# A change to a kernel

A Trainium2 kernel in Tile for eight cores. Each change is traced through the code before it is run; then its result is given, and at the end why.

## The inputs

From the reference program:

~~~python
kernel_name = 'mk_adj_ffn_d1_adj_r2_f63699'
~~~

The reference program's inputs, by name, type and shape, before any split over the cores:

~~~text
x: bfloat16 [16, 512, 128]
adj: bfloat16 [16, 512, 512]
L0_gnn_Wq: bfloat16 [128, 128]
L0_gnn_Wk: bfloat16 [128, 128]
L0_gnn_Wv: bfloat16 [128, 128]
L0_gnn_Wo: bfloat16 [128, 128]
L0_gnn_bo: bfloat16 [128]
L0_ffn_router_w: bfloat16 [8, 128]
L0_ffn_w1: bfloat16 [8, 341, 128]
L0_ffn_w2: bfloat16 [8, 128, 341]
L0_ffn_w3: bfloat16 [8, 341, 128]
~~~

## The kernel

This version passes the check below. Lines that stand in the diff are not repeated here, as marked.

~~~python
from concourse import mybir
from concourse.libnrt import PhysicalAddress, get_dma_mask_from_physical, logical_to_physical_core_id
from concourse.masks import make_identity
BF = mybir.dt.bfloat16
F32 = mybir.dt.float32
U32 = mybir.dt.uint32
ALU = mybir.AluOpType
ACT = mybir.ActivationFunctionType
AX = mybir.AxisListType
SH = ("core_a", "core_b", "hbm")
GROUPS = [list(range(8))]
H = 341
# ... lines 13 to 18 stand in the diff
        "x": (SH, None, None),
        "adj": (SH, None, None),
        "L0_ffn_w1": (SH, None, None),
        "L0_ffn_w2": (SH, None, None),
        "L0_ffn_w3": (SH, None, None),
    }
def kernel(tc, ins, outs):
# ... lines 26 to 36 stand in the diff
        rw = cp.tile([8, 128], BF, name="rw")
        bo_b = cp.tile([128, 128], BF, name="bo_b")
        adj_sb = cp.tile([128, 2, 4, 512], BF, name="adj_sb")
# ... lines 40 to 51 stand in the diff
            w = ins["L0_ffn_" + n]
            SP.dma_start(out=w13[:, i, 0:2], in_=w[0, 0:256].rearrange("(k p) c -> p k c", p=128))
            SP.dma_start(out=w13[0:85, i, 2], in_=w[0, 256:341])
        SP.dma_start(out=w2n[:], in_=ins["L0_ffn_w2"][0])
        SP.dma_start(out=wn[:, 3], in_=ins["L0_gnn_Wo"][:, :])
        SP.dma_start(out=rw[:], in_=ins["L0_ffn_router_w"][:, :])
# ... lines 58 to 118 stand in the diff
            for g in range(2):
                PE.transpose(
                    pw4[:, g * 128 : g * 128 + 128], wo_pad[:, g].rearrange("p h d -> p (h d)"), ident[:]
                )
# ... lines 123 to 129 stand in the diff
            for t in range(4):
# ... lines 131 to 227 stand in the diff
                    pd[:, t * 4 : t * 4 + 4], ob[:, t * 128 : t * 128 + 128], sel4[:], start=(t == 0), stop=(t == 3)
                )
            rf = wp.tile([128, 16], F32, name="rf", tag="rf")
            rd = wp.tile([128, 16, 32], BF, name="rd", tag="rd")
            V.reciprocal(rf[:], pd[:, 0:16])
            V.tensor_copy(rd[:], rf[:].rearrange("p (a o) -> p a o", o=1).to_broadcast([128, 16, 32]))
            for t in range(4):
                PE.matmul(
                    pd[:, 512 + t * 128 : 512 + t * 128 + 128],
                    rd[:, t * 4 : t * 4 + 4].rearrange("p h j -> p (h j)"),
                    ident[:],
                    start=(t == 0),
                    stop=(t == 3),
                )
# ... lines 242 to 248 stand in the diff
                for g in range(2):
                    PE.matmul(
                        p[:, t * 128 : t * 128 + 128],
                        oT[b, g][:, t * 128 : t * 128 + 128],
                        woT[:, g],
                        start=(n == 0),
# ... lines 255 to 303 stand in the diff
            V.tensor_tensor(
                gates[:, b], m1[:], z2[:].rearrange("p (t o) -> p t o", o=1).to_broadcast([128, 4, 8]), ALU.mult
# ... lines 306 to 312 stand in the diff
            SP.dma_start(
                out=gb[:, b],
# ... lines 315 to 360 stand in the diff
                    cc.wait_entry_barrier(synchronizes=[every[:, b, 1:8]])
                    inc = 0
                    for r in range(1, 8):
                        ph = logical_to_physical_core_id(arm.logical + r, arm.node_id_4, trn_type="TRN2")
                        inc += bin(get_dma_mask_from_physical(ph, root)).count("1")
                    cc.wait_inc(recv, inc, acquire=[every[:, b, 1:8]])
            SP.dma_start(
# ... lines 368 to 391 stand in the diff
~~~

## The check

Each version is built for the chip and then run in the instruction-level simulator with its race detector on. The run must end, and the outputs must be finite and agree with the reference within bounds. A version can fail by a data race, a semaphore race, a deadlock, NaN or inf, wrong values, a read of memory that it has not written, or a refusal by the build. The simulator fills memory that was never written with NaN and refuses most reads of bytes that still belong to an earlier tile. Tile gives a tile its slot at its first write; tiles of one tag take their slots in the order in which the code first writes them, while other ready work may be reordered; a deadlock over slots is found when the kernel is built. The race detector takes semaphore waits and drains, with what follows from them, as order. Queue order serves between TensorE's matmuls and transposes, except in the row-tile case below; on another engine it does not order a compute instruction's write after an earlier compute instruction's read, whatever the distance. It also counts as data races, when nothing orders them, two engines on one PSUM bank and 32-partition quadrant, reads included; two matmuls from different row tiles of one tiling mode into one bank and quadrant; and two Pool instructions in which different Q7 cores both read or both write the same 16 partitions, the cores being counted from each operand's start partition. A wait on an engine's compute instruction covers its earlier compute instructions. Most reads of SBUF or PSUM bytes last written under another tensor's name are refused, padding included.

## Change 1, to the kernel above

~~~diff
--- before.py
+++ after.py
@@ -13,6 +13,8 @@
 KT = [(0, 128), (128, 128), (256, 85)]
 W3O = 342
 W2O = 684
+SIG = 2.0**-59
+LSIG = 40.8956838
 WC = 1068
 def input_shard_spec():
     return {
@@ -26,11 +28,13 @@
     nc = tc.nc
     x, adj, out = ins["x"], ins["adj"], outs[0]
     V, S, G, PE, SP = nc.vector, nc.scalar, nc.gpsimd, nc.tensor, nc.sync
+    ET = mybir.EngineType
     with (
         tc.sbuf_pool(name="const", bufs=1) as cp,
         tc.sbuf_pool(name="work", bufs=3) as wp,
         tc.psum_pool(name="ps", bufs=3) as ps,
         tc.psum_pool(name="acc", bufs=2) as pa,
+        tc.manual_schedule(engines={ET.PE, ET.Activation, ET.DVE, ET.Pool}),
     ):
         x_sb = cp.tile([128, 2, 4, 128], BF, name="x_sb")
         wn = cp.tile([128, 4, 128], BF, name="wn")
@@ -40,12 +44,43 @@
         w13 = cp.tile([128, 2, 3, 128], BF, name="w13")
         w2n = cp.tile([128, H], BF, name="w2n")
         warm = cp.tile([128, 1], F32, name="warm")
+        ident = cp.tile([128, 128], BF, name="ident")
+        identf = cp.tile([128, 128], F32, name="identf")
+        mhalf = cp.tile([128, 4], F32, name="mhalf")
+        eps6 = cp.tile([128, 1], F32, name="eps6")
+        epsl = cp.tile([128, 1], F32, name="epsl")
+        sel4 = cp.tile([128, 4], BF, name="sel4")
+        krow = cp.tile([128, 1], F32, name="krow")
+        iota8i = cp.tile([128, 8], mybir.dt.int32, name="iota8i")
+        iota8 = cp.tile([128, 8], F32, name="iota8")
+        wqT = cp.tile([128, 2, 4, 32], BF, name="wqT")
+        wkT = cp.tile([128, 2, 4, 32], BF, name="wkT")
+        wvT = cp.tile([128, 128], BF, name="wvT")
+        wo_pad = cp.tile([128, 2, 4, 32], BF, name="wo_pad")
+        woT = cp.tile([128, 2, 128], BF, name="woT")
+        rwT = cp.tile([128, 8], F32, name="rwT")
+        wown = cp.tile([128, WC], BF, name="wown")
+        wall = cp.tile([128, 8, WC], BF, name="wall")
+        qT = cp.tile([128, 2, 2, 512], BF, name="qT")
+        kT = cp.tile([128, 2, 2, 512], BF, name="kT")
+        vp = cp.tile([128, 2, 4, 8, 32], BF, name="vp")
+        adjT = cp.tile([128, 2, 4, 512], BF, name="adjT")
+        nmT = cp.tile([128, 2, 512], BF, name="nmT")
+        x2 = cp.tile([128, 2, 4, 128], F32, name="x2")
+        xb = cp.tile([128, 2, 4, 128], F32, name="xb")
+        xn2T = cp.tile([128, 2, 512], BF, name="xn2T")
+        gd = nc.dram_tensor("gd", [2, 8, 4, 128], BF)
+        gb = cp.tile([128, 2, 4096], BF, name="gb")
+        gates = cp.tile([128, 2, 4, 8], BF, name="gates")
+        ys = cp.tile([128, 2, 512], BF, name="ys")
+        every = cp.tile([128, 2, 8, 512], BF, name="every")
         V.memset(warm[:], 0.0)
+        S.dma_start(out=wn[:, 0], in_=ins["L0_gnn_Wq"][:, :])
+        SP.dma_start(out=x_sb[:, 0], in_=x[0].rearrange("(p t) c -> p t c", t=4))
+        S.dma_start(out=wn[:, 1], in_=ins["L0_gnn_Wk"][:, :])
+        SP.dma_start(out=adj_sb[:, 0], in_=adj[0].rearrange("(p t) k -> p t k", t=4))
         S.activation(warm[:], warm[:], ACT.Exp)
-        SP.dma_start(out=x_sb[:, 0], in_=x[0].rearrange("(p t) c -> p t c", t=4))
-        for i, n in enumerate(["Wq", "Wk", "Wv"]):
-            S.dma_start(out=wn[:, i], in_=ins["L0_gnn_" + n][:, :])
-        SP.dma_start(out=adj_sb[:, 0], in_=adj[0].rearrange("(p t) k -> p t k", t=4))
+        SP.dma_start(out=wn[:, 2], in_=ins["L0_gnn_Wv"][:, :])
         SP.dma_start(out=x_sb[:, 1], in_=x[1].rearrange("(p t) c -> p t c", t=4))
         SP.dma_start(out=adj_sb[:, 1], in_=adj[1].rearrange("(p t) k -> p t k", t=4))
         for i, n in enumerate(["w1", "w3"]):
@@ -58,61 +93,58 @@
         SP.dma_start(
             out=bo_b[:], in_=ins["L0_gnn_bo"][:].rearrange("(o c) -> o c", o=1).to_broadcast([128, 128])
         )
-        ident = cp.tile([128, 128], BF, name="ident")
         make_identity(nc, ident[:])
-        identf = cp.tile([128, 128], F32, name="identf")
+        G.memset(mhalf[:], -0.5)
+        G.memset(eps6[:], 1e-6)
+        G.memset(epsl[:], 1e-6 * SIG)
+        V.memset(wqT[:], 0.0)
+        V.memset(wkT[:], 0.0)
+        V.memset(vp[:, 0], 0.0)
+        V.memset(vp[:, 0, :, :, 16:17], 1.0)
+        V.memset(nmT[:], 0.0)
+        i32 = ident[:].rearrange("p (h j) -> p h j", j=32)[:, :, 16]
         V.tensor_copy(identf[:], ident[:])
-        mhalf = cp.tile([128, 4], F32, name="mhalf")
-        G.memset(mhalf[:], -0.5)
-        eps6 = cp.tile([128, 1], F32, name="eps6")
-        G.memset(eps6[:], 1e-6)
-        sel4 = cp.tile([128, 4], BF, name="sel4")
-        V.tensor_copy(sel4[:], ident[:].rearrange("p (h j) -> p h j", j=32)[:, :, 16])
-        krow = cp.tile([128, 1], F32, name="krow")
-        V.tensor_reduce(krow[:], ident[:].rearrange("p (h j) -> p h j", j=32)[:, :, 16], AX.X, ALU.add)
-        iota8i = cp.tile([128, 8], mybir.dt.int32, name="iota8i")
-        G.iota(iota8i[:], pattern=[[1, 8]], base=0, channel_multiplier=0)
-        iota8 = cp.tile([128, 8], F32, name="iota8")
-        G.tensor_copy(iota8[:], iota8i[:])
+        V.tensor_copy(sel4[:], i32)
+        V.tensor_reduce(krow[:], i32, AX.X, ALU.add)
+        def late_consts():
+            G.memset(vp[:, 1], 0.0)
+            G.memset(vp[:, 1, :, :, 16:17], 1.0)
+            G.memset(wo_pad[:], 0.0)
+            G.memset(wown[:, 341:342], 0.0)
+            G.memset(wown[:, 683:684], 0.0)
+            G.memset(wown[:, W2O + 256 : W2O + 384], 0.0)
+            G.iota(iota8i[:], pattern=[[1, 8]], base=0, channel_multiplier=0)
+            G.tensor_copy(iota8[:], iota8i[:])
         def psb(dt=F32, name="big"):
             n = 1024 if dt == F32 else 2048
             return ps.tile([128, n], dt, name=name, tag="big")
-        wqT = cp.tile([128, 2, 4, 32], BF, name="wqT")
-        wkT = cp.tile([128, 2, 4, 32], BF, name="wkT")
-        wvT = cp.tile([128, 128], BF, name="wvT")
-        G.memset(wqT[:], 0.0)
-        G.memset(wkT[:], 0.0)
-        pw = psb(BF, "pw")
-        for i in range(3):
-            PE.transpose(pw[:, i * 128 : i * 128 + 128], wn[:, i], ident[:])
-        V.tensor_scalar(
-            wqT[:, :, :, 0:16], pw[:, 0:128].rearrange("p (g h d) -> p g h d", g=2, d=16), 0.25, None, ALU.mult
-        )
-        V.tensor_copy(wkT[:, :, :, 0:16], pw[:, 128:256].rearrange("p (g h d) -> p g h d", g=2, d=16))
-        V.tensor_copy(wvT[:], pw[:, 256:384])
-        wo_pad = cp.tile([128, 2, 4, 32], BF, name="wo_pad")
-        woT = cp.tile([128, 2, 128], BF, name="woT")
-        rwT = cp.tile([128, 8], F32, name="rwT")
-        G.memset(wo_pad[:], 0.0)
-        wown = cp.tile([128, WC], BF, name="wown")
-        wall = cp.tile([128, 8, WC], BF, name="wall")
-        G.memset(wown[:], 0.0)
-        def prep_ffn():
+        def prep_qkv():
+            pw = psb(BF, "pw")
+            for i in range(2):
+                PE.transpose(pw[:, i * 128 : i * 128 + 128], wn[:, i], ident[:])
+            S.activation(
+                wqT[:, :, :, 0:16], pw[:, 0:128].rearrange("p (g h d) -> p g h d", g=2, d=16), ACT.Copy, scale=0.25
+            )
+            S.copy(wkT[:, :, :, 0:16], pw[:, 128:256].rearrange("p (g h d) -> p g h d", g=2, d=16))
+        def prep_v():
+            pw = psb(BF, "pwv")
+            PE.transpose(pw[:, 0:128], wn[:, 2], ident[:])
+            S.copy(wvT[:], pw[:, 0:128])
+        def prep_w13():
             pw2 = psb(BF, "pw2")
             for i in range(2):
                 for k, (o, n) in enumerate(KT):
                     PE.transpose(pw2[:, i * 342 + o : i * 342 + o + n], w13[0:n, i, k], ident[0:n, 0:n])
-            V.tensor_copy(wown[:, 0:341], pw2[:, 0:341])
-            V.tensor_copy(wown[:, 342:683], pw2[:, 342:683])
+            V.tensor_copy(
+                wown[:, 0:684].rearrange("p (a n) -> p a n", a=2)[:, :, 0:341],
+                pw2[:, 0:684].rearrange("p (a n) -> p a n", a=2)[:, :, 0:341],
+            )
+        def prep_w2():
             pw3 = psb(BF, "pw3")
             for k, (o, n) in enumerate(KT):
                 PE.transpose(pw3[0:n, k * 128 : k * 128 + 128], w2n[:, o : o + n], ident[:])
             V.tensor_copy(wown[:, W2O : W2O + 256], pw3[:, 0:256])
             V.tensor_copy(wown[0:85, W2O + 256 : W2O + 384], pw3[0:85, 256:384])
-            with tc.collective(replica_groups=GROUPS, shared_outs=[wall[:]], sems=1) as cc:
-                (recv,) = cc.sems
-                inc = cc.remote_dma_broadcast_einops(wall[:], wown[:], remote_sem=recv, repeat="R p f -> S p R f")
-                cc.wait_inc(recv, inc, acquire=[wall[:]])
         def prep_wo():
             V.tensor_copy(wo_pad[:, :, :, 0:16], wn[:, 3].rearrange("p (g h d) -> p g h d", g=2, d=16))
             pw4 = psb(BF, "pw4")
@@ -123,7 +155,7 @@
             PE.transpose(pw4[:, 256:264], rw[:], ident[0:8, 0:8])
             V.tensor_copy(woT[:], pw4[:, 0:256].rearrange("p (g c) -> p g c", g=2))
             V.tensor_copy(rwT[:], pw4[:, 256:264])
-        def layernorm(src, xn, tag):
+        def ln_stats(src, tag):
             st = wp.tile([128, 4, 6], F32, name="st" + tag, tag="st")
             mv = wp.tile([128, 4, 2], F32, name="mv" + tag, tag="mv")
             rs = wp.tile([128, 4], F32, name="rs" + tag, tag="rs")
@@ -131,97 +163,210 @@
                 V.bn_stats(st[:, t], src[:, t])
             for t in range(4):
                 V.bn_aggr(mv[:, t], st[:, t])
+            return mv, rs
+        def ln_rstd(mv, rs):
             G.tensor_scalar(rs[:], mv[:, :, 1], 1e-5, None, ALU.add)
             G.tensor_tensor(rs[:], rs[:], mhalf[:], ALU.pow)
+        def ln_apply(src, xn, mv, rs):
             for t in range(4):
                 V.tensor_scalar(xn[:, t], src[:, t], mv[:, t, 0:1], rs[:, t : t + 1], ALU.subtract, ALU.mult)
-        qT = cp.tile([128, 2, 2, 512], BF, name="qT")
-        kT = cp.tile([128, 2, 2, 512], BF, name="kT")
-        vp = cp.tile([128, 2, 4, 8, 32], BF, name="vp")
-        G.memset(vp[:], 0.0)
-        G.memset(vp[:, :, :, :, 16:17], 1.0)
-        adjT = cp.tile([128, 2, 4, 512], BF, name="adjT")
-        x2 = cp.tile([128, 2, 4, 128], F32, name="x2")
-        xn2T = cp.tile([128, 2, 512], BF, name="xn2T")
-        gd = nc.dram_tensor("gd", [2, 8, 4, 128], BF)
-        gb = cp.tile([128, 2, 4096], BF, name="gb")
-        gates = cp.tile([128, 2, 4, 8], BF, name="gates")
-        def qkv(b):
-            xnT = wp.tile([128, 512], BF, name="xnT")
-            xn = wp.tile([128, 4, 128], BF, name="xn", tag="xn")
-            layernorm(x_sb[:, b], xn, "a%d" % b)
+        xnT = {}
+        def ln1(b):
+            xnT[b] = wp.tile([128, 512], BF, name="xnT", tag="xnT", bufs=2)
+            xn = wp.tile([128, 4, 128], BF, name="xn", tag="xn", bufs=2)
+            mv, rs = ln_stats(x_sb[:, b], "a%d" % b)
+            ln_rstd(mv, rs)
+            return xn, mv, rs
+        def ln1b(b, a):
+            xn, mv, rs = a
+            ln_apply(x_sb[:, b], xn, mv, rs)
             pt = psb(BF, "pt")
             for t in range(4):
                 PE.transpose(pt[:, t * 128 : t * 128 + 128], xn[:, t], ident[:])
-            V.tensor_copy(xnT[:], pt[:, 0:512])
-            for g in range(2):
-                p = psb(F32, "pqk")
-                PE.matmul(p[:, 0:512], wqT[:, g].rearrange("p h d -> p (h d)"), xnT[:], start=True, stop=True)
-                PE.matmul(p[:, 512:1024], wkT[:, g].rearrange("p h d -> p (h d)"), xnT[:], start=True, stop=True)
+            V.tensor_copy(xnT[b][:], pt[:, 0:512])
+        def qk(b, g):
+            p = psb(F32, "pqk")
+            PE.matmul(p[:, 0:512], wqT[:, g].rearrange("p h d -> p (h d)"), xnT[b][:], start=True, stop=True)
+            PE.matmul(p[:, 512:1024], wkT[:, g].rearrange("p h d -> p (h d)"), xnT[b][:], start=True, stop=True)
+            if b == 0:
+                S.copy(qT[:, g, b], p[:, 0:512])
+            else:
+                V.tensor_tensor(qT[:, g, b], p[:, 0:512], nmT[:, g], ALU.add)
+            V.tensor_scalar(kT[:, g, b], p[:, 512:1024], krow[:], None, ALU.add)
+        def vproj(b):
+            p = psb(F32, "pv")
+            for t in range(4):
+                PE.matmul(
+                    p[:, t * 128 : t * 128 + 128], xnT[b][:, t * 128 : t * 128 + 128], wvT[:], start=(t == 0), stop=(t == 3)
+                )
+            V.tensor_copy(vp[:, b, :, :, 0:16], p[:, 0:512].rearrange("p (t h d) -> p t h d", t=4, d=16))
+        def adj_prep(b, half, eng):
+            p = psb(BF, "padj")
+            for kk in range(2):
+                kt = half * 2 + kk
+                for qt in range(4):
+                    PE.transpose(
+                        p[:, (kk * 4 + qt) * 128 : (kk * 4 + qt) * 128 + 128],
+                        adj_sb[:, b, qt].rearrange("p (k t) -> p t k", t=4)[:, kt],
+                        ident[:],
+                    )
+            d = adjT[:, b, half * 2 : half * 2 + 2].rearrange("p a q -> p (a q)")
+            if eng is S:
+                S.activation(d, p[:, 0:1024], ACT.Identity, bias=epsl[:], scale=SIG)
+            else:
+                V.tensor_scalar(d, p[:, 0:1024], 1e-6, SIG, ALU.add, ALU.mult)
+        def score_flag():
+            pg = psb(F32, "pgram")
+            for i, w in enumerate((wqT, wkT)):
+                for g in range(2):
+                    m = w[:, g].rearrange("p h d -> p (h d)")
+                    PE.matmul(
+                        pg[:, (i * 2 + g) * 128 : (i * 2 + g) * 128 + 128], m, m, start=(i + g == 0), stop=(i + g == 2)
+                    )
+            rr = cp.tile([128, 4], F32, name="rr")
+            for h in range(4):
+                V.tensor_reduce(
+                    rr[h * 32 : h * 32 + 32, :],
+                    pg[h * 32 : h * 32 + 32, 0:512].rearrange("p (a n) -> p a n", a=4)[:, :, h * 32 : h * 32 + 32],
+                    AX.X,
+                    ALU.add,
+                    apply_absolute_value=True,
+                )
+            for i in range(4):
+                PE.matmul(
+                    pg[0:1, 512 + i * 128 : 640 + i * 128], rr[:, i : i + 1], identf[:], start=(i == 0), stop=(i == 3)
+                )
+            r2 = cp.tile([1, 2], F32, name="r2")
+            fl = cp.tile([1, 1], mybir.dt.int32, name="fl")
+            V.tensor_reduce(r2[:], pg[0:1, 512:1024].rearrange("p (a n) -> p a n", a=2), AX.X, ALU.max)
+            V.tensor_scalar(fl[:], r2[:, 0:1], r2[:, 1:2], 0.0615, ALU.mult, ALU.is_gt)
+            rv = nc.values_load(
+                fl[:],
+                engines=(ET.PE, ET.Activation, ET.DVE),
+                min_val=0,
+                max_val=1,
+                skip_runtime_bounds_check_because="the comparison writes 0 or 1",
+            )
+            return rv
+        def true_max():
+            for b in range(2):
                 if b == 0:
-                    S.copy(qT[:, g, b], p[:, 0:512])
+                    q_, k_ = qT[:, :, 0], kT[:, :, 0]
                 else:
-                    V.tensor_copy(qT[:, g, b], p[:, 0:512])
-                V.tensor_scalar(kT[:, g, b], p[:, 512:1024], krow[:], None, ALU.add)
-            p = psb(F32, "pv")
-            for t in range(4):
-                PE.matmul(
-                    p[:, t * 128 : t * 128 + 128], xnT[:, t * 128 : t * 128 + 128], wvT[:], start=(t == 0), stop=(t == 3)
-                )
-            V.tensor_copy(vp[:, b, :, :, 0:16], p[:, 0:512].rearrange("p (t h d) -> p t h d", t=4, d=16))
-        def adj_prep(b):
-            for half in range(2):
-                p = psb(BF, "padj")
-                for kk in range(2):
-                    kt = half * 2 + kk
-                    for qt in range(4):
+                    mv, rs = ln_stats(x_sb[:, 1], "f")
+                    V.tensor_scalar(rs[:], mv[:, :, 1], 1e-5, None, ALU.add)
+                    S.activation(rs[:], rs[:], ACT.Sqrt)
+                    V.reciprocal(rs[:], rs[:])
+                    xn = wp.tile([128, 4, 128], BF, name="xnm", tag="xn", bufs=2)
+                    ln_apply(x_sb[:, 1], xn, mv, rs)
+                    pt = psb(BF, "ptm")
+                    for t in range(4):
+                        PE.transpose(pt[:, t * 128 : t * 128 + 128], xn[:, t], ident[:])
+                    xm = wp.tile([128, 512], BF, name="xm", tag="xm", bufs=1)
+                    V.tensor_copy(xm[:], pt[:, 0:512])
+                    qkm = wp.tile([128, 2, 2, 512], BF, name="qkm", tag="qkm", bufs=1)
+                    for g in range(2):
+                        p = psb(F32, "pqkm")
+                        for i, w in enumerate((wqT, wkT)):
+                            PE.matmul(
+                                p[:, i * 512 : i * 512 + 512],
+                                w[:, g].rearrange("p h d -> p (h d)"),
+                                xm[:],
+                                start=True,
+                                stop=True,
+                            )
+                            V.tensor_copy(qkm[:, i, g], p[:, i * 512 : i * 512 + 512])
+                    q_, k_ = qkm[:, 0], qkm[:, 1]
+                nmn = wp.tile([128, 4, 2, 4, 32], BF, name="nmn", tag="nmn", bufs=1)
+                V.memset(nmn[:], 0.0)
+                for t in range(4):
+                    la = wp.tile([128, 512], F32, name="la", tag="la", bufs=2)
+                    S.activation(la[:], adj_sb[:, b, t], ACT.Ln, bias=eps6[:])
+                    mx = wp.tile([128, 8], F32, name="mx", tag="mx", bufs=2)
+                    for g in range(2):
+                        for h in range(4):
+                            p = psb(F32, "psm")
+                            PE.matmul(
+                                p[:, 0:512],
+                                q_[h * 32 : h * 32 + 32, g, t * 128 : t * 128 + 128],
+                                k_[h * 32 : h * 32 + 32, g],
+                                start=True,
+                                stop=True,
+                            )
+                            sm = wp.tile([128, 512], F32, name="sm", tag="sm", bufs=2)
+                            V.tensor_tensor(
+                                sm[:].rearrange("q (t p) -> q t p", t=4),
+                                p[:, 0:512].rearrange("q (t p) -> q t p", t=4),
+                                la[:].rearrange("q (p t) -> q t p", t=4),
+                                ALU.add,
+                            )
+                            V.tensor_reduce(mx[:, g * 4 + h : g * 4 + h + 1], sm[:], AX.X, ALU.max)
+                    V.tensor_scalar(
+                        nmn[:, t, :, :, 16], mx[:].rearrange("p (g h) -> p g h", g=2), -1.0, LSIG, ALU.mult, ALU.add
+                    )
+                for g in range(2):
+                    p = psb(BF, "pnm")
+                    for t in range(4):
                         PE.transpose(
-                            p[:, (kk * 4 + qt) * 128 : (kk * 4 + qt) * 128 + 128],
-                            adj_sb[:, b, qt].rearrange("p (k t) -> p t k", t=4)[:, kt],
-                            ident[:],
+                            p[:, t * 128 : t * 128 + 128], nmn[:, t, g].rearrange("p h j -> p (h j)"), ident[:]
                         )
-                d = adjT[:, b, half * 2 : half * 2 + 2].rearrange("p a q -> p (a q)")
-                if b == 0 and half == 0:
-                    S.activation(d, p[:, 0:1024], ACT.Identity, bias=eps6[:])
-                else:
-                    V.tensor_scalar(d, p[:, 0:1024], 1e-6, None, ALU.add)
+                    if b == 0:
+                        V.tensor_tensor(qT[:, g, 0], qT[:, g, 0], p[:, 0:512], ALU.add)
+                    else:
+                        V.tensor_copy(nmT[:, g], p[:, 0:512])
+            S.activation(warm[:], warm[:], ACT.Exp)
         oT = {}
-        unit = [0]
-        def att(b, g):
-            po = pa.tile([128, 512], F32, name="po", tag="acc")
-            for kt in range(4):
-                pr = wp.tile([128, 4, 512], BF, name="pr", tag="pr")
-                for hp in range(2):
-                    p = psb(F32, "ps")
-                    for hh in range(2):
-                        h = hp * 2 + hh
-                        PE.matmul(
-                            p[:, hh * 512 : hh * 512 + 512],
-                            kT[h * 32 : h * 32 + 32, g, b, kt * 128 : kt * 128 + 128],
-                            qT[h * 32 : h * 32 + 32, g, b],
-                            start=True,
-                            stop=True,
-                        )
-                    ex = wp.tile([128, 2, 512], BF, name="ex", tag="ex")
-                    S.activation(ex[:].rearrange("p a q -> p (a q)"), p[:], ACT.Exp)
-                    unit[0] += 1
-                    E = G if unit[0] % 5 in (1, 3) else V
-                    E.tensor_tensor(
-                        pr[:, hp * 2 : hp * 2 + 2],
-                        ex[:],
-                        adjT[:, b, kt : kt + 1].to_broadcast([128, 2, 512]),
-                        ALU.mult,
-                    )
-                for h in range(4):
-                    PE.matmul(
-                        po[h * 32 : h * 32 + 32, :],
-                        vp[:, b, kt, g * 4 + h],
-                        pr[:, h],
-                        start=(kt == 0),
-                        stop=(kt == 3),
-                    )
+        po = {}
+        sp_ = {}
+        pr_ = {}
+        UN = [(b, g, kt, hp) for b in range(2) for g in range(2) for kt in range(4) for hp in range(2)]
+        def smat(i):
+            if i >= 32:
+                return
+            b, g, kt, hp = UN[i]
+            p = psb(F32, "ps")
+            for hh in range(2):
+                h = hp * 2 + hh
+                PE.matmul(
+                    p[:, hh * 512 : hh * 512 + 512],
+                    kT[h * 32 : h * 32 + 32, g, b, kt * 128 : kt * 128 + 128],
+                    qT[h * 32 : h * 32 + 32, g, b],
+                    start=True,
+                    stop=True,
+                )
+            sp_[i] = p
+        def expu(i):
+            b, g, kt, hp = UN[i]
+            if hp == 0:
+                pr_[i // 2] = wp.tile([128, 4, 512], BF, name="pr", tag="pr")
+            ex = wp.tile([128, 2, 512], BF, name="ex", tag="ex", bufs=4)
+            S.activation(ex[:].rearrange("p a q -> p (a q)"), sp_.pop(i)[:], ACT.Exp)
+            E = G if i in POOLU else V
+            E.tensor_tensor(
+                pr_[i // 2][:, hp * 2 : hp * 2 + 2],
+                ex[:],
+                adjT[:, b, kt : kt + 1].to_broadcast([128, 2, 512]),
+                ALU.mult,
+            )
+        def pv(j):
+            if j < 0:
+                return
+            b, g, kt, _ = UN[2 * j]
+            if kt == 0:
+                po[b, g] = pa.tile([128, 512], F32, name="po", tag="acc")
+            pr = pr_.pop(j)
+            for h in range(4):
+                PE.matmul(
+                    po[b, g][h * 32 : h * 32 + 32, :],
+                    vp[:, b, kt, g * 4 + h],
+                    pr[:, h],
+                    start=(kt == 0),
+                    stop=(kt == 3),
+                )
+        nrm = {}
+        def norm_a(b, g):
             ob = wp.tile([128, 512], BF, name="ob", tag="ob")
-            V.tensor_copy(ob[:], po[:])
+            V.tensor_copy(ob[:], po[b, g][:])
             pd = psb(F32, "pd")
             for t in range(4):
                 PE.matmul(
@@ -242,7 +387,12 @@
             o = wp.tile([128, 512], BF, name="o", tag="o", bufs=4)
             V.tensor_tensor(o[:], ob[:], pd[:, 512:1024], ALU.mult)
             oT[b, g] = o
-        def post(b):
+        pst = {}
+        def post_xb(b):
+            G.tensor_tensor(
+                xb[:, b], x_sb[:, b], bo_b[:].rearrange("p (o c) -> p o c", o=1).to_broadcast([128, 4, 128]), ALU.add
+            )
+        def post_a(b):
             p = psb(F32, "pwo")
             n = 0
             for t in range(4):
@@ -255,49 +405,51 @@
                         stop=(n == 7),
                     )
                     n += 1
-            xb = wp.tile([128, 4, 128], F32, name="xb", tag="xb")
-            G.tensor_tensor(xb[:], x_sb[:, b], bo_b[:].rearrange("p (o c) -> p o c", o=1).to_broadcast([128, 4, 128]), ALU.add)
-            V.tensor_tensor(x2[:, b], xb[:], p[:, 0:512].rearrange("p (t c) -> p t c", t=4), ALU.add)
-            xnf = wp.tile([128, 4, 128], F32, name="xnf", tag="xnf")
-            layernorm(x2[:, b], xnf, "b%d" % b)
+            V.tensor_tensor(x2[:, b], xb[:, b], p[:, 0:512].rearrange("p (t c) -> p t c", t=4), ALU.add)
+            mv, rs = ln_stats(x2[:, b], "b%d" % b)
+            ln_rstd(mv, rs)
+            pst[b] = (mv, rs)
+        def post_b(b):
+            xnf = wp.tile([128, 4, 128], F32, name="xnf", tag="xnf", bufs=2)
+            ln_apply(x2[:, b], xnf, *pst[b])
             pt = psb(F32, "pt2")
             for t in range(4):
                 PE.transpose(pt[:, t * 128 : t * 128 + 128], xnf[:, t], identf[:])
-            xfT = wp.tile([128, 512], F32, name="xfT", tag="xfT")
+            xfT = wp.tile([128, 512], F32, name="xfT", tag="xfT", bufs=2)
             S.copy(xfT[:], pt[:, 0:512])
             V.tensor_copy(xn2T[:, b], pt[:, 0:512])
+            pst[b] = xfT
+        def post_c(b):
+            xfT = pst[b]
             pl = psb(F32, "pl")
             for t in range(4):
                 PE.matmul(
                     pl[:, t * 8 : t * 8 + 8], xfT[:, t * 128 : t * 128 + 128], rwT[:], start=(t == 0), stop=(t == 3)
                 )
-            lg = wp.tile([128, 4, 8], F32, name="lg", tag="lg")
-            tv = wp.tile([128, 4, 8], F32, name="tv", tag="tv")
-            ti = wp.tile([128, 4, 8], U32, name="ti", tag="ti")
-            tf = wp.tile([128, 4, 8], F32, name="tf", tag="tf")
+            T = lambda n: wp.tile([128, 4, 8], F32, name=n, tag=n, bufs=2)
+            lg, tv, tf, ee, et, er, m1, m2 = [T(n) for n in ("lg", "tv", "tf", "ee", "et", "er", "m1", "m2")]
+            ti = wp.tile([128, 4, 8], U32, name="ti", tag="ti", bufs=2)
             V.tensor_copy(lg[:].rearrange("p t e -> p (t e)"), pl[:, 0:32])
             for t in range(4):
                 V.max(tv[:, t], lg[:, t])
                 V.max_index(ti[:, t], tv[:, t], lg[:, t])
+            V.tensor_tensor(ee[:], lg[:], tv[:, :, 0:1].to_broadcast([128, 4, 8]), ALU.subtract)
+            S.activation(et[:], ee[:], ACT.Tanh, scale=0.5)
             V.tensor_copy(tf[:], ti[:])
-            ee = wp.tile([128, 4, 8], F32, name="ee", tag="ee")
-            V.tensor_tensor(ee[:], lg[:], tv[:, :, 0:1].to_broadcast([128, 4, 8]), ALU.subtract)
-            et = wp.tile([128, 4, 8], F32, name="et", tag="et")
-            er = wp.tile([128, 4, 8], F32, name="er", tag="er")
-            S.activation(et[:], ee[:], ACT.Tanh, scale=0.5)
-            V.tensor_scalar(er[:], et[:], -1.0, 1.0, ALU.mult, ALU.add)
-            V.reciprocal(er[:], er[:])
-            V.scalar_tensor_tensor(ee[:], et[:], 1.0, er[:], ALU.add, ALU.mult)
-            zz = wp.tile([128, 4], F32, name="zz", tag="zz")
-            V.tensor_reduce(zz[:], ee[:], AX.X, ALU.add)
-            m1 = wp.tile([128, 4, 8], F32, name="m1", tag="m1")
-            m2 = wp.tile([128, 4, 8], F32, name="m2", tag="m2")
             i8 = iota8[:].rearrange("p (o e) -> p o e", o=1).to_broadcast([128, 4, 8])
             V.tensor_tensor(m1[:], i8, tf[:, :, 0:1].to_broadcast([128, 4, 8]), ALU.is_equal)
             V.tensor_tensor(m2[:], i8, tf[:, :, 1:2].to_broadcast([128, 4, 8]), ALU.is_equal)
             V.tensor_tensor(m1[:], m1[:], m2[:], ALU.add)
+            pst[b] = (ee, et, er, m1)
+        def post_d(b):
+            ee, et, er, m1 = pst[b]
+            V.tensor_scalar(er[:], et[:], -1.0, 1.0, ALU.mult, ALU.add)
+            V.reciprocal(er[:], er[:])
+            V.scalar_tensor_tensor(ee[:], et[:], 1.0, er[:], ALU.add, ALU.mult)
+            zz = wp.tile([128, 4], F32, name="zz", tag="zz", bufs=2)
+            V.tensor_reduce(zz[:], ee[:], AX.X, ALU.add)
             V.tensor_tensor(m1[:], m1[:], ee[:], ALU.mult)
-            z2 = wp.tile([128, 4], F32, name="z2", tag="z2")
+            z2 = wp.tile([128, 4], F32, name="z2", tag="z2", bufs=2)
             V.tensor_reduce(z2[:], m1[:], AX.X, ALU.add)
             V.scalar_tensor_tensor(z2[:], zz[:], 1e-9, z2[:], ALU.mult, ALU.add)
             V.reciprocal(z2[:], z2[:])
@@ -306,7 +458,7 @@
             )
             pg = psb(BF, "pg")
             PE.transpose(pg[0:32, 0:128], gates[:, b].rearrange("p t e -> p (t e)"), ident[:])
-            gt = wp.tile([32, 128], BF, name="gt", tag="gt")
+            gt = wp.tile([32, 128], BF, name="gt", tag="gt", bufs=2)
             V.tensor_copy(gt[:], pg[0:32, 0:128])
             for t in range(4):
                 SP.dma_start(out=gd[b, :, t], in_=gt[t * 8 : t * 8 + 8])
@@ -315,46 +467,61 @@
                 in_=gd[b : b + 1].rearrange("o e t p -> o (e t p)").to_broadcast([128, 4096]),
             )
         py = {}
-        def ffn_expert(b, e):
-            if e == 0:
+        FT = [(b, e, k) for b in range(2) for e in range(8) for k in range(3)]
+        xg_ = {}
+        ph_ = {}
+        hh_ = {}
+        def xgate(b, e, eng):
+            xg = wp.tile([128, 512], BF, name="xg", tag="xg", bufs=4)
+            eng.tensor_tensor(xg[:], xn2T[:, b], gb[:, b, e * 512 : e * 512 + 512], ALU.mult)
+            xg_[b, e] = xg
+        def ffn_in(i):
+            if i >= 48:
+                return
+            b, e, k = FT[i]
+            o, n = KT[k]
+            ph = psb(F32, "ph")
+            PE.matmul(ph[0:n, 0:512], wall[:, e, o : o + n], xn2T[:, b], start=True, stop=True)
+            PE.matmul(ph[0:n, 512:1024], wall[:, e, W3O + o : W3O + o + n], xg_[b, e][:], start=True, stop=True)
+            ph_[i] = ph
+        def ffn_act(i):
+            b, e, k = FT[i]
+            o, n = KT[k]
+            ph = ph_.pop(i)
+            sl = wp.tile([128, 512], BF, name="sl", tag="sl")
+            S.activation(sl[0:n], ph[0:n, 0:512], ACT.Silu)
+            hh = wp.tile([128, 512], BF, name="hh", tag="hh")
+            V.tensor_tensor(hh[0:n], sl[0:n], ph[0:n, 512:1024], ALU.mult)
+            hh_[i] = hh
+        def ffn_out(i):
+            b, e, k = FT[i]
+            o, n = KT[k]
+            if e == 0 and k == 0:
                 py[b] = pa.tile([128, 512], F32, name="py", tag="acc")
-            xg = wp.tile([128, 512], BF, name="xg", tag="xg")
-            E = G if e % 2 == 1 else V
-            E.tensor_tensor(xg[:], xn2T[:, b], gb[:, b, e * 512 : e * 512 + 512], ALU.mult)
-            for k, (o, n) in enumerate(KT):
-                ph = psb(F32, "ph")
-                PE.matmul(ph[0:n, 0:512], wall[:, e, o : o + n], xn2T[:, b], start=True, stop=True)
-                PE.matmul(ph[0:n, 512:1024], wall[:, e, W3O + o : W3O + o + n], xg[:], start=True, stop=True)
-                sl = wp.tile([128, 512], BF, name="sl", tag="sl")
-                S.activation(sl[0:n], ph[0:n, 0:512], ACT.Silu)
-                hh = wp.tile([128, 512], BF, name="hh", tag="hh")
-                V.tensor_tensor(hh[0:n], sl[0:n], ph[0:n, 512:1024], ALU.mult)
-                for t in range(4):
-                    PE.matmul(
-                        py[b][:, t * 128 : t * 128 + 128],
-                        hh[0:n, t * 128 : t * 128 + 128],
-                        wall[0:n, e, W2O + k * 128 : W2O + k * 128 + 128],
-                        start=(e == 0 and k == 0 and t == 0),
-                        stop=(e == 7 and k == 2 and t == 3),
-                    )
-        ys = cp.tile([128, 2, 512], BF, name="ys")
-        every = cp.tile([128, 2, 8, 512], BF, name="every")
-        G.memset(every[:].bitcast(F32), 0.0)
-        def final(b, cc):
+            hh = hh_.pop(i)
+            for t in range(4):
+                PE.matmul(
+                    py[b][:, t * 128 : t * 128 + 128],
+                    hh[0:n, t * 128 : t * 128 + 128],
+                    wall[0:n, e, W2O + k * 128 : W2O + k * 128 + 128],
+                    start=(e == 0 and k == 0 and t == 0),
+                    stop=(e == 7 and k == 2 and t == 3),
+                )
+        def final_send(b, cc):
             V.tensor_tensor(ys[:, b], py[b][:], x2[:, b].rearrange("p t c -> p (t c)"), ALU.add)
-            V.tensor_copy(every[:, b, 0], ys[:, b])
+            G.tensor_copy(every[:, b, 0], ys[:, b])
             recv = cc.sems[b]
-            for arm in tc.SwitchCoreId([mybir.EngineType.Pool], n=256):
+            for arm in tc.SwitchCoreId([ET.Pool], n=256):
                 rank = arm.logical % 8
                 root = logical_to_physical_core_id(arm.logical - rank, arm.node_id_4, trn_type="TRN2")
                 if rank:
-                    pa = PhysicalAddress.from_phys(root, node_id=arm.node_id_4)
+                    pa_ = PhysicalAddress.from_phys(root, node_id=arm.node_id_4)
                     cc.remote_dma(
                         every[:, b, rank],
                         ys[:, b],
                         remote_sem=recv,
-                        pid=pa.pnc,
-                        routing_id=pa.rid,
+                        pid=pa_.pnc,
+                        routing_id=pa_.rid,
                         dma_engine_mask=get_dma_mask_from_physical(arm.pa.phys, root),
                     )
                 else:
@@ -368,24 +535,104 @@
                 out=out.rearrange("(r b) (p t) c -> b p r (t c)", b=2, t=4)[b],
                 in_=every[:, b],
             )
-        qkv(0)
-        adj_prep(0)
-        att(0, 0)
-        qkv(1)
-        adj_prep(1)
-        att(0, 1)
-        prep_wo()
-        prep_ffn()
-        post(0)
-        att(1, 0)
-        att(1, 1)
+        POOLU = {2, 6, 10, 14, 18, 22, 26, 30}
+        a0 = ln1(0)
+        prep_qkv()
+        late_consts()
+        ln1b(0, a0)
+        rv = score_flag()
+        qk(0, 0)
+        qk(0, 1)
+        adj_prep(0, 0, S)
+        for arm in tc.Switch({ET.PE: rv, ET.Activation: rv, ET.DVE: rv}, 2):
+            if arm == 1:
+                true_max()
+        smat(0)
+        smat(1)
+        prep_v()
+        vproj(0)
+        st = {}
+        def at(i):
+            if i == 0:
+                adj_prep(0, 1, V)
+            elif i == 3:
+                st["a1"] = ln1(1)
+            elif i == 5:
+                ln1b(1, st["a1"])
+            elif i == 7:
+                qk(1, 0)
+            elif i == 8:
+                vproj(1)
+            elif i == 9:
+                qk(1, 1)
+            elif i == 10:
+                norm_a(0, 0)
+            elif i == 11:
+                prep_w13()
+            elif i == 12:
+                prep_w2()
+            elif i == 13:
+                adj_prep(1, 0, V)
+            elif i == 14:
+                prep_wo()
+            elif i == 15:
+                adj_prep(1, 1, V)
+                post_xb(0)
+            elif i == 18:
+                norm_a(0, 1)
+            elif i == 19:
+                post_a(0)
+            elif i == 22:
+                post_b(0)
+            elif i == 23:
+                post_c(0)
+            elif i == 24:
+                post_d(0)
+            elif i == 26:
+                norm_a(1, 0)
+                G.memset(every[:].bitcast(F32), 0.0)
+        def step(i):
+            expu(i)
+            smat(i + 2)
+            if i % 2 == 1:
+                pv((i - 3) // 2)
+            at(i)
+        for i in range(13):
+            step(i)
+        with tc.collective(replica_groups=GROUPS, shared_outs=[wall[:]], sems=1) as cc:
+            (recv,) = cc.sems
+            inc = cc.remote_dma_broadcast_einops(wall[:], wown[:], remote_sem=recv, repeat="R p f -> S p R f")
+            for i in range(13, 30):
+                step(i)
+            cc.wait_inc(recv, inc, acquire=[wall[:]])
+        step(30)
+        step(31)
+        pv(15)
+        xgate(0, 0, V)
+        xgate(0, 1, V)
+        xgate(0, 2, V)
+        post_xb(1)
         with tc.collective(replica_groups=GROUPS, shared_outs=[every[:]], sems=2) as cc:
-            for e in range(4):
-                ffn_expert(0, e)
-            post(1)
-            for e in range(4, 8):
-                ffn_expert(0, e)
-            final(0, cc)
-            for e in range(8):
-                ffn_expert(1, e)
-            final(1, cc)
+            ffn_in(0)
+            norm_a(1, 1)
+            ffn_in(1)
+            for i in range(48):
+                ffn_act(i)
+                b, e, k = FT[i]
+                if k == 0:
+                    n = b * 8 + e + 3
+                    if n < 16:
+                        xgate(n // 8, n % 8, V if n == 8 else G)
+                if i == 1:
+                    post_a(1)
+                elif i == 3:
+                    post_b(1)
+                elif i == 5:
+                    post_c(1)
+                elif i == 7:
+                    post_d(1)
+                ffn_in(i + 2)
+                ffn_out(i)
+                if i == 23:
+                    final_send(0, cc)
+            final_send(1, cc)
~~~

### Trace

**Step 1. Inventory of the diff.**
- Constants: `SIG = 2.0**-59` and `LSIG` are new.
- Context: `tc.manual_schedule(engines={PE, Activation, DVE, Pool})` fixes these four engines to code order. SP stays free.
- Tiles: most const tiles move up. `epsl`, `nmT`, `xb` become const tiles, and `rr`, `r2`, `fl` are new.
- DMA: `wn[:, 0]` and `wn[:, 1]` go on ACT, `wn[:, 2]` on SP.
- Memsets: `wqT`, `wkT`, `vp[:, 0]`, `nmT` on DVE. `late_consts` has `vp[:, 1]`, `wo_pad` and three pieces of `wown` on Pool.
- Prep, layernorm and qkv are split. `adj_prep` scales by `SIG`, and `qk(1, g)` adds `nmT`.
- New: `score_flag`, `values_load`, `true_max` under `tc.Switch`.
- Attention becomes `smat`/`expu`/`pv`, the FFN `xgate`/`ffn_in`/`ffn_act`/`ffn_out`. `final_send` copies `every[:, b, 0]` on Pool.
- The driver interleaves these. The weight broadcast's wait moves to after step 29.

**Step 2. Is every byte of `wown` written before the broadcast?** The full memset is gone. The pieces are 341:342, 683:684 and 940:1068 (W2O + 256 = 940, +384 = 1068 = `WC`). `prep_w13` writes 0:341 and 342:683, and `prep_w2` writes 684:940 and then 0:85 of 940:1068. The union is 0:1068 on all partitions. The merged copy reads PSUM at `i * 342 + 0..340`, and the transposes fill 128 + 128 + 85 = 341 columns there. An 85-wide bf16 transpose also zeroes the next half-word, as the Trainium skill states on its PSUM page. That is column 341 or 683, which the copy skips. `prep_w13` runs at step 11 and `prep_w2` at 12; the broadcast follows `for i in range(13)`. Complete.

**Step 3. Can the PSUM slots deadlock under fixed order?** `big` has three slots of 4 KiB (two banks each), six banks in all, and `acc` has two of one bank. That is exactly eight.
- Before the loop, `smat(0)` and `smat(1)` hold two slots; `pwv` and then `pv` pass through the third.
- Trip 0: `expu(0)` reads tile 0, `smat(2)` takes a slot, and `adj_prep(0, 1, V)` takes the third.
- Trip 15: tiles 16 and 17 are live and `padj` has the third. Every item of `at` finishes with its tile before the next item.
- Trip 31: `smat(33)` returns, and nothing is live.
- FFN: `ffn_in(0)`, `pd`, `ffn_in(1)` occupy three. `ffn_act(0)` frees one before `ffn_in(2)`. At i = 1, `ph` 2 and `pwo` are live, then `ffn_in(3)`.

No tile is used after a fourth one needs its slot. For `acc`, `po[0,0]` gets its last matmuls in `pv(3)` at step 9 and is read at 10; `po[0,1]` starts at step 11. `po[1,0]` runs over steps 19 to 25 and is read at 26. `pv(15)` precedes `norm_a(1, 1)`, which precedes `py[0]`. Never more than two.

**Step 4. SBUF rings.** `pr` has three slots: tile j is first written at step 2j, and `pv(j)` runs at 2j + 3, before tile j+3 at 2j + 6. `ex` has four. For `xg` with four: tiles 0 to 2 are made ahead and tile 3 at i = 0. Tile 4 at i = 3 reuses tile 0, whose last reader `ffn_in(2)` was issued at i = 0. Tile 8 (V) comes at i = 15, after `post_d(1)` at i = 7. The last, n = 15, comes at b = 1, e = 4. `xn` with two slots: the arm's `xnm` comes between batches 0 and 1, after batch 0's readers. No ring closes on itself.

**Step 5. Are producers ahead of consumers in code?**
- `adjT` batch 0, kt 2 is first used at step 4 and made at 0. Batch 1: kt 0 used at 16, made at 13; kt 2 used at 20, made at 15.
- `smat(16)` at step 14 needs `qk(1, 0)` from 7. `smat(24)` at 22 needs `qk(1, 1)` from 9.
- `vp[:, 1]` is used by `pv(8)` at 19; `vproj(1)` is at 8.
- `post_a(0)` at 19 needs `woT` (14), `xb` (15) and `oT[0, 1]` (18).
- `ffn_in(0)` needs `wall`, acquired by `cc.wait_inc(recv, inc, acquire=[wall[:]])`.

All are ahead.

**Step 6. `score_flag`.** The four Gram matmuls have `start=(i + g == 0)`, true only for the first, and fill bank 0 in disjoint 128-column parts. By the PSUM page the first clears the bank's bits and the others overwrite. The four reduces cover partitions 0, 32, 64, 96 and all four columns of `rr`. The second group lands on `pg[0:1, 512:1024]`, bank 1, with one start. `r2` reads all 512 written columns. `fl` is a product compared with 0.0615, so 0 or 1. All operands are written, and each DVE instruction has at most one PSUM tensor input.

**Step 7. The Switch.** PE, ACT and DVE branch. Does the arm use Pool? It calls `ln_stats` and `ln_apply`, which are DVE, and replaces `ln_rstd` by `V.tensor_scalar`, `ACT.Sqrt`, `V.reciprocal`. Nothing in it is Pool or DMA. Engines agree because all three load the same `fl`. How waits balance over an untaken arm is Tile's work, and no printed line shows it.

**Step 8. Values in either arm.** Untaken: `nmT` is zero, so q gets nothing added. `adjT` is (adj + 1e-6)·2^-59 on both engines (`epsl` = 1e-6·SIG). Numerator and the ones column carry the same factor, so it cancels in `ob` times the reciprocal. Magnitudes near 1e-16 and 1e15 fit bf16. Taken: k rows with index 16 hold 1 from `krow`, so q row 16 adds −max + LSIG, LSIG being 59·ln 2. `nmn[:, t, :, :, 16]` transposes onto row 32h + 16. Key order: `la` viewed as `q t p` matches `kT` columns t·128 + p. The batch-0 add has one PSUM input. The arm ends on `Exp`, restoring that table function.

**Step 9. PSUM conflicts.** `smat` uses row tiles 32h, but the two heads go to separate banks; a reuse follows ACT's read. The arm's `psm` tiles are each read by DVE before their slot is reused. `pt2` is read by ACT and DVE in one bank; Tile's bank tracking serializes two engines there. `pv` writes four quadrants with full-K rows.

**Step 10. Collectives.** Could the root's Pool `wait_inc` in `final_send(0)` stall the ring? Later `xgate` on Pool waits behind it, but peers with `rank` nonzero send without needing the root's batch 1. `every` is zeroed at step 26, before its collective. The Pool copy into slot 0 is disjoint from slots 1:8, which the barrier covers. The SP store reads `every[:, b]` after the Pool wait.

**Step 11. Space.** Const tiles come to about 104 KB and work about 70 KB, well below 208 KiB.

**Step 12. Weighing.** No fault follows from the printed lines. The riskiest new access is `nmT` and `qT` written inside a conditional arm and used outside; `V.memset(nmT[:], 0.0)` and the unconditional `qk` writes close it for the untaken arm. What remains open is the builder's treatment of the Switch under a manual schedule. The forecast is a pass.

Verdict before the run: it passes the check (chance of passing: 80 in 100).

### Result

The version passed the check.

## Why change 1 passed

A near version read memory that it had not written, or went out of bounds:

~~~text
concourse.bass_interp.WorkerFailure: Worker process crashed during simulation: 1 (exit code 1), 3 (exit code 1), 4 (exit code 1), 5 (exit code 1), 8 (exit code 1)
Worker 1 raised RuntimeError: Attempt to read data for sbuf tensor wown_131 (id: 29) accessed memory that's partially uninitialized
(The other workers' errors are in this exception's `raised`, and on stderr.)
~~~

From that version to this one:

~~~diff
--- before.py
+++ after.py
@@ -111,4 +111,5 @@
             G.memset(vp[:, 1, :, :, 16:17], 1.0)
             G.memset(wo_pad[:], 0.0)
+            G.memset(wown[:, 341:342], 0.0)
             G.memset(wown[:, 683:684], 0.0)
             G.memset(wown[:, W2O + 256 : W2O + 384], 0.0)
~~~

The narrowest place is the removed `G.memset(wown[:], 0.0)`, which in the earlier kernel covered the whole tile, padding included. `remote_dma_broadcast_einops(wall[:], wown[:], ...)` still reads all 1068 columns, so each one needs a writer.

`prep_w13` writes only 0:341 and 342:683, because its copy takes `[:, :, 0:341]` of each 342-wide half. `prep_w2` writes 684:940 on all partitions, and 940:1068 on the first 85. Columns 341 and 683, and partitions 85 to 127 of 940:1068, are left for `late_consts`. Its three memsets 341:342, 683:684 and 940:1068 cover these holes (the last spans all partitions, and `prep_w2` later overwrites its first 85), and all writers stand in code before the broadcast.

The near version lacked `G.memset(wown[:, 341:342], 0.0)`. Its message names `wown_131` as "partially uninitialized"; the reader is likely the broadcast, which the message does not name, but no other printed line reads `wown`.

The deciding rule comes from the check and the message: most reads of never-written bytes are refused, padding included. It applies although no printed matmul uses column 341: `ffn_in` reads `wall` at `o : o + n`, ending at 341, and at `W3O + o : W3O + o + n`, starting at 342. What a chip would do without the memset was not run.

The trace in hindsight. The forecast was right. Step 2 decided it: it formed the union 0:1068, named the 341:342 memset as one of the pieces, and set all writers before the broadcast.

Step 10 is false in "Later `xgate` on Pool waits behind it": `cc.wait_inc` by default executes nothing and holds no engine. For the same reason "The SP store reads `every[:, b]` after the Pool wait" is false: there is no Pool wait, and the store itself waits for the count on the acquired buffers.

The pass settles step 12's doubt about `tc.Switch` under the manual schedule as far as building and the arm that ran; which arm ran is not shown. Step 8's magnitudes rest on a guess about inputs that are not printed.

To carry over. When a whole-tile memset is cut down to pieces, list every column and partition that each remaining write covers, and compare the union with the widest read, here a broadcast of the whole tile, padding included.
